# A change to a kernel

A Trainium2 kernel in raw Bass. Each change is traced through the code before it is run; then its result is given, and at the end why.

## The kernel

This version passes the check below. Parts that the changes do not touch are left out, as marked.

~~~python
from contextlib import ExitStack
import concourse.bass as bass
from concourse import mybir
F32 = mybir.dt.float32
BF16 = mybir.dt.bfloat16
ALU = mybir.AluOpType
ACT = mybir.ActivationFunctionType
AX = mybir.AxisListType
P = 128
BANK = 512
MASKED = -1e30
GN_EPS = 1e-5
LN_EPS = 1e-5
class Batch:
    def __init__(self, register, offset):
        self.register = register
        self.offset = offset
        self.number = offset if register is None else register + offset if offset else register
        self.is_first = register is None and offset == 0
class Signal:
    def __init__(self, ctx, nc, name, per, base=0):
        self.sem = ctx.enter_context(nc.semaphore(name))
        self.per = per
        self.base = base
    def at(self, batch, count):
        constant = self.base + batch.offset * self.per + count
        return constant if batch.register is None else batch.register * self.per + constant
def mamba_attention_moe(nc, x, W_in, conv_w, conv_b, W_x, W_dt, b_dt, A_log, D, W_out, gn_gamma, gn_beta,
                        w_attn, w_proj, router_w, router_b, expert_w, expert_b, out):
    B, C, HH, WW = x.shape
    T = HH * WW
    DI = W_in.shape[1] // 2
    R = W_dt.shape[0]
    NS = (W_x.shape[1] - R) // 2
    E = router_w.shape[1]
    H = 8
    DH = C // H
    G = 4
    CG = C // G
    TB = T // P
    NH = T // BANK
    QB = BANK // P
    CH = P // NS
    NJ = DI // CH
    NG = 4
    JG = NJ // NG
    GW = P // NG
    SCALE = float(DH) ** -0.5
    K1 = C + 32
    KQ = 9 * DH + 3
    QUAD = 4
# ... lines 52 to 54 left out
    q_parts_dram = nc.dram_tensor("q_parts_dram", (3, C, T), BF16, kind="Internal").ap()
    k_parts_dram = nc.dram_tensor("k_parts_dram", (5, C, T), BF16, kind="Internal").ap()
    t1_dram = nc.dram_tensor("t1_dram", (B, P, TB * C), F32, kind="Internal").ap()
    zeros_dram = nc.dram_tensor("zeros_dram", (3, 4, T), BF16, kind="Internal").ap()
    max_parts_dram = nc.dram_tensor("max_parts_dram", (3 * H, T), BF16, kind="Internal").ap()
    with ExitStack() as ctx:
        def sb(name, shape, dt=F32):
            return ctx.enter_context(nc.sbuf_tensor(name, shape, dt))
        ps = ctx.enter_context(nc.psum_tensor("ps", [P, 8, BANK], F32))
        def banks(n, k=1):
            return ps[:, n:n + k, :].rearrange("p a b -> p (a b)")
# ... lines 66 to 151 left out
        weights_in = ctx.enter_context(nc.semaphore("weights_in"))
        masks_built = ctx.enter_context(nc.semaphore("masks_built"))
        dve_setup = ctx.enter_context(nc.semaphore("dve_setup"))
        pe_setup = ctx.enter_context(nc.semaphore("pe_setup"))
        act_setup = ctx.enter_context(nc.semaphore("act_setup"))
        pool_chain = ctx.enter_context(nc.semaphore("pool_chain"))
        zeros_set = ctx.enter_context(nc.semaphore("zeros_set"))
        zeros_out = ctx.enter_context(nc.semaphore("zeros_out"))
        LOADS = 21
        a_spread_ready = ctx.enter_context(nc.semaphore("a_spread_ready"))
        setup_dmas = [0]
        with nc.Block() as block:
            @block.sync
            def _(sp):
                sp.wait_ge(dve_setup, 5)
                def load(dst, src, strided=False):
                    sp.dma_start(dst, src, allow_slow_non_contiguous=strided).then_inc(weights_in, 16)
                    setup_dmas[0] += 1
# ... lines 170 to 191 left out
                sp.wait_ge(zeros_set, 1)
                sp.dma_start(zeros_dram[:, :, :], q_stack[64:67, 0:QUAD, :]).then_inc(zeros_out, 16)
            @block.vector
            def _(dve):
# ... lines 196 to 236 left out
            def _(act):
                act.wait_ge(weights_in, 16 * LOADS)
                act.activation(a_exp, a_log, ACT.Exp).then_inc(act_setup, 1)
            @block.tensor
            def _(pe):
                pe.wait_ge(weights_in, 16 * LOADS)
                pe.matmul(ps[:, 0, 0:DI], w_x_dt_t[:, :], w_dt[:, :], start=True, stop=True).then_inc(pe_setup, 1)
                pe.wait_ge(a_spread_ready, 1)
                pe.matmul(ps[:, 1, 0:NJ], a_spread.rearrange("p n e -> p (n e)"), chunk_of, start=True, stop=True)\
                  .then_inc(pe_setup, 1)
# ... lines 247 to 249 left out
                def then(ins):
                    ins.then_inc(pool_chain, 1)
                    step[0] += 1
                    pool.wait_ge(pool_chain, step[0])
                def diagonal(tile, pattern, base, fill=1.0, op=ALU.not_equal, mult=1):
                    then(pool.affine_select(out=tile, in_=tile, pattern=pattern, compare_op=op, fill=fill,
                                            base=base, channel_multiplier=mult))
                then(pool.memset(state_sum[:, :], 0.0))
                then(pool.memset(fold[:, :, :], 0.0))
                for n in range(NS):
                    diagonal(state_sum[:, :], [[-1, CH]], -CH * n)
                then(pool.memset(chunk_of, 1.0))
                diagonal(chunk_of, [[-CH, NJ]], 0, 0.0, ALU.is_ge)
                diagonal(chunk_of, [[CH, NJ]], CH - 1, 0.0, ALU.is_ge, -1)
                pool.sem_inc(masks_built, 1)
                then(pool.memset(ident[:, :], 0.0))
                then(pool.memset(ident_bf[:, :], 0.0))
                diagonal(ident[:, :], [[-1, P]], 0)
                diagonal(ident_bf[:, :], [[-1, P]], 0)
                then(pool.memset(pick[:, :, :, :], 0.0))
                for part_row in range(3):
                    diagonal(pick[:, :, :, :], [[-CH, JG], [0, NS], [-1, CH]], -32 * part_row)
                then(pool.memset(mask_q[:, :], 0.0))
                diagonal(mask_q[:, :], [[-1, P]], 0, MASKED, ALU.is_ge)
                then(pool.memset(mask_k[:, :], 0.0))
                diagonal(mask_k[:, :], [[1, P]], 0, MASKED, ALU.is_ge, -1)
                then(pool.memset(group_mean[:, :, :], 1.0 / CG))
                diagonal(group_mean[:, :, :], [[-CG, G], [0, CG]], 0, 0.0, ALU.is_ge)
                diagonal(group_mean[:, :, :], [[CG, G], [0, CG]], CG - 1, 0.0, ALU.is_ge, -1)
        def signal(name, per, base=0):
            return Signal(ctx, nc, name, per, base)
        SCORE_STEPS = [(i, h, 2 if i < QB else 1) for quad in range(H // QUAD) for i in range(TB)
                       for h in range(quad * QUAD, (quad + 1) * QUAD, 2 if i < QB else 1)]
        NSCORE = len(SCORE_STEPS)
        GROUPS = [(quad, half) for quad in range(H // QUAD) for half in range(NH)]
        KEY_STEPS = [(n, quad, half, j) for n, (quad, half) in enumerate(GROUPS) for j in range(QB * (half + 1))]
        NKEY = len(KEY_STEPS)
        LAST_STEP = [max(s for s, ks in enumerate(KEY_STEPS) if ks[0] == n) for n in range(len(GROUPS))]
        LAG = 2
        UNITS = 2 * NJ
        UNITS_IN = (2, 2, 2, 1, 0, 2, 2, 0, 2, 1, 2, 1, 1, 1, 2, 1, 0, 0, 1, 1, 2, 1, 1, 2, 0, 1, 0, 1)
        FOLDS = ((0, 0, 13), (0, 1, 13), (1, 0, 18), (1, 1, 19))
        TURNS = ((1, "attn_t", 0), (1, "attn_t", 1), (2, "proj", 0), (8, "xn_t", 0), (9, "xn_t", 1),
                 (11, "router", 0), (13, "expert", 0), (15, "expert", 1), (16, "expert", 2), (16, "expert", 3),
                 (19, "expert", 4), (20, "expert", 5), (22, "expert", 6), (22, "expert", 7), (26, "out_t", 0),
                 (27, "out_t", 1))
        VARIANCE_AT, SCALE_AT, GATES_AT = 3, 6, 12
        BEFORE = len(UNITS_IN) - NKEY
        assert sum(UNITS_IN) == UNITS
        ROUNDS = [(n - BEFORE if n >= BEFORE else None, list(range(sum(UNITS_IN[:n]), sum(UNITS_IN[:n + 1]))),
                   [(kind, index) for at, kind, index in TURNS if at == n]) for n in range(len(UNITS_IN))]
        ACC = 4
        RING = (0, 1, 5, 6, 7)
        x_in = signal("x_in", 32)
        residual_in = signal("residual_in", 16)
        t1_stored = signal("t1_stored", 16)
# ... lines 306 to 308 left out
        qk_parts_out = signal("qk_parts_out", 16 * 8)
        stacks_in = [signal(f"stacks_in_{quad}", 16 * 7) for quad in range(2)]
        max_t_out = signal("max_t_out", 16)
        max_in = signal("max_in", 16)
# ... lines 313 to 327 left out
        max_t_ps = signal("max_t_ps", 1)
        weights_ps = signal("weights_ps", QUAD * NKEY)
        values_added = signal("values_added", NKEY)
        heads_t_ps = signal("heads_t_ps", len(GROUPS))
# ... lines 332 to 392 left out
        held = {name: ctx.enter_context(nc.semaphore(f"held_{name}")) for name in ("pe", "dve", "sp")}
        def hold(engine, name):
            engine.sem_inc(held[name])
        def chunk(k):
            g, q = k % NG, k // NG
            return g, q, JG * g + q
        def halves(n):
            return slice(n * BANK, (n + 1) * BANK)
        def tokens(i):
            return slice(i * P, (i + 1) * P)
        def tokens_by_channels(bank):
            return banks(bank).rearrange("p (i c) -> p i c", c=C)
        def pipeline(engine, program):
            depth = 4
            for t in range(B + depth):
                program(*(Batch(None, t - k) if 0 <= t - k < B else None for k in range(depth + 1)))
# ... lines 409 to 427 left out
        def ring_places(c, b, f):
            return {user: n for n, user in enumerate(ring_users(c, b, f))}
        def bank_read(user, c, b, f):
            kind, n = user
            return {"dt": (decayed, c), "u": (driven, c), "scores": (exped, b), "heads": (attn_ready, b),
                    "attn_t": (attn_t_copied, f), "proj": (t2_ready, f), "xn_t": (xnt_copied[1], f),
                    "router": (gate_centred, f), "expert": (weighted, f), "out_t": (x_out_copied, f)}[kind] + (n + 1,)
        def scale(engine, n, batch):
            engine.tensor_tensor(xn[:, n, :, :], xcen[:, n, :, :],
                                 ln_s[:, n, 4, :].unsqueeze(2).to_broadcast([P, TB, C]), ALU.mult)\
                  .then_inc(xn_ready[n].sem, 1)
        with nc.Block() as block:
            @block.sync
            def _(sp):
                def program(a, c, p, b, f):
# ... lines 443 to 466 left out
                    if p:
# ... lines 468 to 471 left out
                        if not p.is_first:
                            for quad in range(2):
                                sp.wait_ge(stacks_in[quad].sem, stacks_in[quad].at(p, 0))
                                hold(sp, "sp")
                        for r, parts in enumerate((qk_high, qk_mid, qk_low)):
# ... lines 477 to 490 left out
                    if p:
                        sp.wait_ge(qk_parts_out.sem, qk_parts_out.at(p, 16 * 8))
                        hold(sp, "sp")
                        for quad in range(2):
                            if b:
                                last_step = LAST_STEP[NH * quad + NH - 1]
                                sp.wait_ge(weights_ps.sem, weights_ps.at(b, QUAD * (last_step + 1)))
                                hold(sp, "sp")
                            heads = slice(quad * QUAD, (quad + 1) * QUAD)
                            sp.wait_ge(zeros_out, 16)
                            sp.dma_start(q_stack[KQ - 3:KQ, heads, :], zeros_dram[:, :, :])\
                              .then_inc(stacks_in[quad].sem, 16)
                            for shift in range(3):
                                rows = slice(3 * DH * shift, 3 * DH * (shift + 1))
                                for stack, src in ((q_stack, q_parts_dram[0:3, :, :]),
                                                   (k_stack, k_parts_dram[shift:shift + 3, :, :])):
                                    sp.dma_start(stack[rows, heads, :],
                                                 src.rearrange("a (d h) t -> (a d) h t", h=H)[:, heads, :])\
                                      .then_inc(stacks_in[quad].sem, 16)
                    if f:
                        sp.wait_ge(x_out_copied.sem, x_out_copied.at(f, NH))
# ... lines 512 to 516 left out
            def _(pool):
                pool.sem_inc(out_stored.sem, out_stored.base)
                def inverse_root(n, batch):
                    pool.wait_ge(ln_var[n].sem, ln_var[n].at(batch, 1))
                    pool.tensor_tensor(ln_s[:, n, 4, :], ln_s[:, n, 3, :], minus_half[:, :], ALU.pow)\
                        .then_inc(ln_rstd[n].sem, 1)
                def program(_, c, p, b, f):
                    def gate_y():
                        pool.wait_ge(skipped.sem, skipped.at(p, 1))
                        pool.tensor_tensor(y, y_skip, z_gate[:, :], ALU.mult).then_inc(y_ready.sem, 1)
                    def group_inverse_root():
                        pool.wait_ge(gn_chain.sem, gn_chain.at(p, 7))
                        pool.tensor_tensor(gn_v[:, 1:2], gn_v[:, 0:1], minus_half[0:C, 0:1], ALU.pow)\
                            .then_inc(gn_rstd.sem, 1)
                    def add_residual():
                        pool.wait_ge(gn_gated.sem, gn_gated.at(p, 1))
                        pool.wait_ge(residual_in.sem, residual_in.at(p, 16))
                        pool.tensor_tensor(x1, x1, residual[:, :], ALU.add).then_inc(x1_ready.sem, 1)
                    def add_softplus():
                        pool.wait_ge(softplus_steps.sem, softplus_steps.at(c, 3))
                        pool.wait_ge(relued.sem, relued.at(c, 1))
                        pool.tensor_tensor(dt, relu, softplus_a, ALU.add).then_inc(dt_ready.sem, 1)
                    def make_u():
                        pool.wait_ge(dt_ready.sem, dt_ready.at(c, 1))
                        pool.tensor_tensor(u, dt, xc[:, :], ALU.mult).then_inc(u_ready.sem, 1)
                    def less_high(n):
                        pool.wait_ge(high_parts.sem, high_parts.at(c, n + 1))
                        pool.tensor_tensor(rest[:, n, :], (dt, u)[n], part[3 * n], ALU.subtract)\
                            .then_inc(rests.sem, 1)
                    def less_mid(n):
                        pool.wait_ge(mid_parts.sem, mid_parts.at(c, n + 1))
                        pool.tensor_tensor(part[3 * n + 2], rest[:, n, :], part[3 * n + 1], ALU.subtract)\
                            .then_inc(low_parts.sem, 1)
                    def normalise_first():
                        inverse_root(0, p)
                        pool.wait_ge(ln_rstd[0].sem, ln_rstd[0].at(p, 1))
                        scale(pool, 0, p)
                    def qk_less_mid():
                        pool.wait_ge(qk_mid.sem, qk_mid.at(p, 1))
                        pool.tensor_tensor(qk_part[2], rest_qk, qk_part[1], ALU.subtract).then_inc(qk_low.sem, 1)
                    for batch, work in ((p, gate_y), (p, group_inverse_root), (c, add_softplus), (c, make_u),
                                        (p, add_residual), (c, lambda: less_high(0)), (p, normalise_first),
                                        (c, lambda: less_high(1)), (c, lambda: less_mid(0)),
                                        (c, lambda: less_mid(1)), (p, qk_less_mid)):
                        if batch:
                            work()
                    if c:
                        pool.wait_ge(c_copied.sem, c_copied.at(c, 1))
                        if p:
                            pool.wait_ge(qk_parts_out.sem, qk_parts_out.at(p, 16 * 8))
                    for k in range(NJ):
                        if c:
                            pool.wait_ge(scanned.sem, scanned.at(c, k + 1))
                            if k >= 2 * NG:
                                pool.wait_ge(folded.sem, folded.at(c, NH * (k // NG - 1)))
                            pool.tensor_tensor(read[:, k % (2 * NG), :], state[:, k % 2, :], c_rep[:, :], ALU.mult)\
                                .then_inc(read_out.sem, 1)
                        if f and k == 1:
                            inverse_root(1, f)
                pipeline(pool, program)
            @block.scalar
            def _(act):
                def program(_, c, p, b, f):
                    def silu_argument():
                        act.wait_ge(conv_ps.sem, conv_ps.at(c, NH))
                        act.activation(silu_h, banks(0, 2), ACT.Identity, bias=conv_bias[:, :])\
                           .then_inc(silu_parts.sem, 1)
                        act.activation(silu_t, banks(0, 2), ACT.Tanh, bias=conv_bias[:, :])\
                           .then_inc(silu_parts.sem, 1)
                    def gate_tanh():
                        act.wait_ge(z_ps.sem, z_ps.at(c, NH))
                        act.activation(z_tanh, banks(0, 2), ACT.Tanh).then_inc(z_tanh_done.sem, 1)
                    def group_norm():
                        act.wait_ge(gn_bias.sem, gn_bias.at(p, 1))
                        act.activation(gn_h, banks(2, 2)[0:C, :], ACT.Identity, bias=gn_v[:, 4:5],
                                       scale=gn_v[:, 2:3]).then_inc(gn_parts.sem, 1)
                        act.activation(gn_t, banks(2, 2)[0:C, :], ACT.Tanh, bias=gn_v[:, 4:5],
                                       scale=gn_v[:, 2:3]).then_inc(gn_parts.sem, 1)
                    def softplus_start():
                        act.wait_ge(dt_ps.sem, dt_ps.at(c, NH))
                        act.activation(softplus_a, banks(0, 2), ACT.Abs, bias=dt_bias[:, :])\
                           .then_inc(softplus_steps.sem, 1)
                        act.activation(relu, banks(0, 2), ACT.Relu, bias=dt_bias[:, :]).then_inc(relued.sem, 1)
                        act.wait_ge(softplus_steps.sem, softplus_steps.at(c, 1))
                        act.activation(softplus_b, softplus_a, ACT.Exp, scale=-1.0).then_inc(softplus_steps.sem, 1)
                    def softplus_end():
                        act.wait_ge(softplus_steps.sem, softplus_steps.at(c, 2))
                        act.activation(softplus_a, softplus_b, ACT.Ln, bias=1.0).then_inc(softplus_steps.sem, 1)
                    def square(n, batch):
                        act.wait_ge(centred[n].sem, centred[n].at(batch, 1))
                        act.activation(xn[:, n, :, :], xcen[:, n, :, :], ACT.Square).then_inc(squared[n].sem, 1)
                    def take_t1():
                        square(0, p)
                        if not p.is_first:
                            act.wait_ge(t1_stored.sem, t1_stored.at(p, 0))
                        act.copy(t1[:, :, :], tokens_by_channels(2)).then_inc(t1_copied.sem, 1)
                    def take_xn_t():
                        act.wait_ge(xnt_ps[0].sem, xnt_ps[0].at(p, NH))
                        if b:
                            act.wait_ge(v_ps.sem, v_ps.at(b, 1))
                        act.copy(xn_t[0:C, 0, :], banks(2, 2)[0:C, :]).then_inc(xnt_copied[0].sem, 1)
                    def take_b():
                        act.wait_ge(bc_ps.sem, bc_ps.at(c, NH))
                        act.copy(b_rep[:, :], banks(0, 2)).then_inc(b_copied.sem, 1)
                    def take_c():
                        act.wait_ge(bc_ps.sem, bc_ps.at(c, 2 * NH))
                        act.copy(c_rep[:, :], banks(0, 2)).then_inc(c_copied.sem, 1)
                    def high(n):
                        ready, src = ((dt_ready, dt), (u_ready, u))[n]
                        act.wait_ge(ready.sem, ready.at(c, 1))
                        act.copy(part[3 * n], src).then_inc(high_parts.sem, 1)
                    def mid(n):
                        act.wait_ge(rests.sem, rests.at(c, n + 1))
                        act.copy(part[3 * n + 1], rest[:, n, :]).then_inc(mid_parts.sem, 1)
                    def high_qk():
                        act.wait_ge(qk_ps.sem, qk_ps.at(p, NH))
                        act.copy(qk_part[0], banks(2, 2)).then_inc(qk_high.sem, 1)
                    def mid_qk():
                        act.wait_ge(qk_rest.sem, qk_rest.at(p, 1))
                        act.copy(qk_part[1], rest_qk).then_inc(qk_mid.sem, 1)
                    for batch, work in ((c, silu_argument), (c, gate_tanh), (c, softplus_start), (p, group_norm),
                                        (c, softplus_end), (c, take_b), (c, lambda: high(0)), (c, take_c),
                                        (p, take_t1), (p, take_xn_t), (c, lambda: high(1)), (c, lambda: mid(0)),
                                        (p, high_qk), (c, lambda: mid(1)), (p, mid_qk)):
                        if batch:
                            work()
                    places = ring_places(c, b, f)
                    def bank_of(user):
                        return banks(RING[places[user] % len(RING)])
                    def decay_unit(k2):
                        k, h = k2 // 2, k2 % 2
                        act.wait_ge(dt_rep.sem, dt_rep.at(c, k2 + 1))
                        if k >= 2:
                            act.wait_ge(scanned.sem, scanned.at(c, k - 1))
                        j = chunk(k)[2]
                        act.activation(decay[:, k % 2, halves(h)], bank_of(("dt", k2)), ACT.Exp,
                                       scale=a_scale[:, j:j + 1])\
                           .then_inc(decayed.sem, 1)
                    def take_turn(turn):
                        kind, n = turn
                        from_bank = bank_of(turn)[0:C, :]
                        if kind == "attn_t":
                            act.wait_ge(attn_t_ps.sem, attn_t_ps.at(f, n + 1))
                            act.copy(attn_t[:, halves(n)], from_bank).then_inc(attn_t_copied.sem, 1)
                        elif kind == "proj":
                            square(1, f)
                        elif kind == "xn_t":
                            act.wait_ge(xnt_ps[1].sem, xnt_ps[1].at(f, n + 1))
# ... lines 665 to 672 left out
                    def copy_sums(n):
                        act.wait_ge(values_added.sem, values_added.at(b, LAST_STEP[n] + 1))
                        if n >= 2:
                            act.wait_ge(heads_t_ps.sem, heads_t_ps.at(b, n - 1))
                        act.copy(acc_sb[:, n % 2, :], banks(ACC)).then_inc(acc_copied.sem, 1)
                    def softmax_step(s, heads):
                        n, quad, half, j = KEY_STEPS[s]
                        w = BANK - max(0, j * P - half * BANK)
                        for hq in heads:
                            e = QUAD * s + hq
                            act.wait_ge(weights_ps.sem, weights_ps.at(b, e + 1))
                            if hq == 0 and s >= 2:
                                act.wait_ge(values_added.sem, values_added.at(b, s - 1))
                            act.activation(probs[:, e % (2 * QUAD), 0:w], bank_of(("scores", e))[:, 0:w],
                                           ACT.Exp, scale=SCALE).then_inc(exped.sem, 1)
                    if c:
                        act.wait_ge(low_parts.sem, low_parts.at(c, 2))
                    for s, units, turns in ROUNDS:
                        if b and s is not None:
                            softmax_step(s, range(QUAD - 1))
                        if c and units:
                            decay_unit(units[0])
# ... lines 695 to 708 left out
            def _(dve):
                def program(_, c, p, b, f):
                    def gate_scan():
                        dve.wait_ge(folded.sem, folded.at(p, NH * JG))
                        dve.scalar_tensor_tensor(y_skip, xc[:, :], d_skip[:, :], banks(2, 2), ALU.mult, ALU.add)\
                           .then_inc(skipped.sem, 1)
                    def take_values():
                        if not b.is_first:
                            dve.wait_ge(values_added.sem, values_added.at(b, 0))
                        dve.wait_ge(v_ps.sem, v_ps.at(b, 1))
                        dve.tensor_copy(v_aug[:, :, :, 0:DH], banks(0).rearrange("p (i h d) -> p i h d", h=H, d=DH))\
                           .then_inc(v_copied.sem, 1)
                    def channel_statistics():
                        dve.wait_ge(out_ps.sem, out_ps.at(p, NH))
                        for h in range(NH):
                            dve.bn_stats(gn_stats[:, h, :], ps[0:C, 2 + h, :]).then_inc(gn_chain.sem, 1)
                        dve.wait_ge(gn_chain.sem, gn_chain.at(p, 2))
                        hold(dve, "dve")
                        dve.bn_aggr(gn_mv[:, :], gn_stats[:, :, :]).then_inc(gn_chain.sem, 1)
                        dve.wait_ge(gn_chain.sem, gn_chain.at(p, 3))
                        dve.scalar_tensor_tensor(gn_mv[:, 1:2], gn_mv[:, 0:1], gn_mv[:, 0:1], gn_mv[:, 1:2],
                                                 ALU.mult, ALU.add).then_inc(gn_chain.sem, 1)
                    mean, mean_sq = gn_group[:, 0:1], gn_group[:, 1:2]
                    def group_variance():
                        dve.wait_ge(gn_ps.sem, gn_ps.at(p, 1))
                        dve.tensor_copy(gn_group[:, :], ps[C:2 * C, 2, 0:2]).then_inc(gn_chain.sem, 1)
                        dve.wait_ge(gn_chain.sem, gn_chain.at(p, 5))
                        dve.scalar_tensor_tensor(gn_v[:, 3:4], mean, mean, mean_sq, ALU.mult, ALU.subtract)\
                           .then_inc(gn_chain.sem, 1)
                        dve.wait_ge(gn_chain.sem, gn_chain.at(p, 6))
                        dve.tensor_scalar(gn_v[:, 0:1], gn_v[:, 3:4], -1.0, GN_EPS, ALU.mult, ALU.add)\
                           .then_inc(gn_chain.sem, 1)
                    def group_scale():
                        dve.wait_ge(gn_rstd.sem, gn_rstd.at(p, 1))
                        dve.tensor_tensor(gn_v[:, 2:3], gn_v[:, 1:2], gn_gamma_half[:, :], ALU.mult)\
                           .then_inc(gn_chain.sem, 1)
                        dve.wait_ge(gn_chain.sem, gn_chain.at(p, 8))
                        dve.scalar_tensor_tensor(gn_v[:, 3:4], mean, gn_v[:, 2:3], gn_beta_half[:, :],
                                                 ALU.mult, ALU.subtract).then_inc(gn_chain.sem, 1)
                        dve.wait_ge(gn_chain.sem, gn_chain.at(p, 9))
                        dve.tensor_scalar(gn_v[:, 4:5], gn_v[:, 3:4], -1.0, None, ALU.mult)\
                           .then_inc(gn_bias.sem, 1)
                    def gate_group_norm():
                        dve.wait_ge(gn_parts.sem, gn_parts.at(p, 2))
                        dve.scalar_tensor_tensor(x1, gn_t, 1.0, gn_h, ALU.add, ALU.mult).then_inc(gn_gated.sem, 1)
                    def convolved():
                        dve.wait_ge(silu_parts.sem, silu_parts.at(c, 2))
                        if p:
                            dve.wait_ge(skipped.sem, skipped.at(p, 1))
                        dve.scalar_tensor_tensor(xc[:, :], silu_t, 1.0, silu_h, ALU.add, ALU.mult)\
                           .then_inc(xc_ready.sem, 1)
                    def centre(n, batch, src):
                        dve.tensor_reduce(ln_s[:, n, 0, :], src, AX.X, ALU.add).then_inc(ln_chain[n].sem, 1)
                        dve.wait_ge(ln_chain[n].sem, ln_chain[n].at(batch, 1))
                        dve.tensor_scalar(ln_s[:, n, 1, :], ln_s[:, n, 0, :], 1.0 / C, None, ALU.mult)\
                           .then_inc(ln_chain[n].sem, 1)
                        dve.wait_ge(ln_chain[n].sem, ln_chain[n].at(batch, 2))
                        dve.tensor_tensor(xcen[:, n, :, :], src,
                                          ln_s[:, n, 1, :].unsqueeze(2).to_broadcast([P, TB, C]), ALU.subtract)\
                           .then_inc(centred[n].sem, 1)
                    def variance(n, batch):
                        dve.wait_ge(squared[n].sem, squared[n].at(batch, 1))
                        dve.tensor_reduce(ln_s[:, n, 2, :], xn[:, n, :, :], AX.X, ALU.add)\
                           .then_inc(ln_chain[n].sem, 1)
                        dve.wait_ge(ln_chain[n].sem, ln_chain[n].at(batch, 3))
                        dve.tensor_scalar(ln_s[:, n, 3, :], ln_s[:, n, 2, :], 1.0 / C, LN_EPS, ALU.mult, ALU.add)\
                           .then_inc(ln_var[n].sem, 1)
                    def centre_first():
                        dve.wait_ge(t1_ps.sem, t1_ps.at(p, 1))
                        centre(0, p, tokens_by_channels(2))
                    def qk_less_high():
                        dve.wait_ge(qk_high.sem, qk_high.at(p, 1))
                        dve.tensor_tensor(rest_qk, banks(2, 2), qk_part[0], ALU.subtract).then_inc(qk_rest.sem, 1)
                    def gated():
                        dve.wait_ge(z_tanh_done.sem, z_tanh_done.at(c, 1))
                        if p:
                            dve.wait_ge(y_ready.sem, y_ready.at(p, 1))
                        dve.scalar_tensor_tensor(z_gate[:, :], z_tanh, 1.0, banks(0, 2), ALU.add, ALU.mult)\
                           .then_inc(z_ready.sem, 1)
                    def row_maxima(s):
                        i, h0, nh = SCORE_STEPS[s]
                        dve.wait_ge(scores_ps.sem, scores_ps.at(b, s + 1))
                        scores = banks(4 + 2 * (s % 2), 2).rearrange("p (h k) -> p h k", h=nh)
                        dve.tensor_reduce(row_max[:, i, h0:h0 + nh], scores[:, :, 0:P * (i + 1)], AX.X, ALU.max,
                                          negate=True).then_inc(row_maxed.sem, 1)
                    beside = (
                        (3, p, gate_scan), (5, c, convolved), (8, c, gated),
                        (12, p, channel_statistics), (14, p, group_variance), (17, p, group_scale),
                        (22, p, gate_group_norm), (26, b, take_values), (28, p, centre_first),
                        (29, p, lambda: variance(0, p)), (41, p, qk_less_high))
                    for s in range(NSCORE):
                        for at, batch, work in beside:
                            if at == s and batch:
                                work()
                        if b:
                            row_maxima(s)
                    if b:
                        dve.wait_ge(row_maxed.sem, row_maxed.at(b, NSCORE))
                        dve.tensor_copy(max_parts[:, :, 0, :], row_max[:, :, :]).then_inc(max_chain.sem, 1)
                        dve.wait_ge(max_chain.sem, max_chain.at(b, 1))
                        dve.tensor_tensor(max_rest[:, :, :], row_max[:, :, :], max_parts[:, :, 0, :], ALU.subtract)\
                           .then_inc(max_chain.sem, 1)
                        dve.wait_ge(max_chain.sem, max_chain.at(b, 2))
                        dve.tensor_copy(max_parts[:, :, 1, :], max_rest[:, :, :]).then_inc(max_chain.sem, 1)
                        dve.wait_ge(max_chain.sem, max_chain.at(b, 3))
                        dve.tensor_tensor(max_parts[:, :, 2, :], max_rest[:, :, :], max_parts[:, :, 1, :],
                                          ALU.subtract).then_inc(max_parts_ready.sem, 1)
                    places = ring_places(c, b, f)
                    def bank_of(user):
                        return banks(RING[places[user] % len(RING)])
                    def take_max_t():
                        dve.wait_ge(max_t_ps.sem, max_t_ps.at(b, 1))
                        dve.tensor_copy(max_t[:, :], banks(ACC).bitcast(BF16)[0:3 * H, :])\
                           .then_inc(max_t_copied.sem, 1)
                    def scan(k):
                        dve.wait_ge(decayed.sem, decayed.at(c, 2 * k + 2))
                        dve.wait_ge(driven.sem, driven.at(c, 2 * k + 2))
                        if k >= 2:
                            dve.wait_ge(read_out.sem, read_out.at(c, k - 1))
                        dve.tensor_tensor_scan(state[:, k % 2, :], decay[:, k % 2, :], drive[:, k % 3, :], 0.0,
                                               ALU.mult, ALU.add).then_inc(scanned.sem, 1)
                    def drive_unit(k2):
                        k, h = k2 // 2, k2 % 2
                        dve.wait_ge(u_rep.sem, u_rep.at(c, k2 + 1))
                        if k >= 3:
                            dve.wait_ge(scanned.sem, scanned.at(c, k - 2))
                        dve.tensor_tensor(drive[:, k % 3, halves(h)], bank_of(("u", k2)), b_rep[:, halves(h)],
                                          ALU.mult)\
                           .then_inc(driven.sem, 1)
                        if h == 0 and k > 0:
                            scan(k - 1)
                    def divide_heads(n):
                        quad, half = GROUPS[n]
                        dve.wait_ge(heads_t_ps.sem, heads_t_ps.at(b, n + 1))
                        if f and n == 0:
                            dve.wait_ge(attn_t_ps.sem, attn_t_ps.at(f, NH))
                        heads = bank_of(("heads", n)).rearrange("p (i h d) -> p i h d", i=QB, d=GW)
                        blocks, hs = slice(half * QB, (half + 1) * QB), slice(quad * QUAD, (quad + 1) * QUAD)
                        dve.reciprocal(den[:, blocks, hs], heads[:, :, :, DH]).then_inc(den_ready.sem, 1)
                        dve.wait_ge(den_ready.sem, den_ready.at(b, n + 1))
                        out_heads = attn[:, blocks, :].rearrange("p i (h d) -> p i h d", d=DH)[:, :, hs, :]
                        dve.tensor_tensor(out_heads, heads[:, :, :, 0:DH],
                                          den[:, blocks, hs].unsqueeze(3).to_broadcast([P, QB, QUAD, DH]),
                                          ALU.mult).then_inc(attn_ready.sem, 1)
                    (shifted, ex, is_1, count_1, first, left, is_2, count_2, both, gate) = (
# ... lines 854 to 856 left out
                    def then(ins):
                        step[0] += 1
                        ins.then_inc(gate_chain.sem, 1)
                        dve.wait_ge(gate_chain.sem, gate_chain.at(f, step[0]))
                    def flat(t):
                        return t.rearrange("p i e -> p (i e)")
                    def per_expert(t):
                        return t.unsqueeze(2).to_broadcast([P, TB, E])
# ... lines 865 to 914 left out
                    def scale_second():
                        dve.wait_ge(ln_rstd[1].sem, ln_rstd[1].at(f, 1))
                        scale(dve, 1, f)
# ... lines 918 to 940 left out
            def _(pe):
                def program(_, c, p, b, f):
                    def project(weights, src, bank, h, rows=P):
                        return pe.matmul(ps[0:rows, bank + h, :], weights, src[:, halves(h)], start=True, stop=True)
                    def to_channels(src, blocks, dst):
                        for n, i in enumerate(blocks):
                            last = pe.transpose(dst[0:C, tokens(n)], src[:, i, :], ident[:, :])
                        return last
                    def by_tokens(src, weights, dst, width):
                        for i in range(TB):
                            last = pe.matmul(dst[:, i * width:(i + 1) * width], src[:, tokens(i)], weights,
                                             start=True, stop=True)
                        return last
                    def fold_round(batch, q, h):
                        pe.wait_ge(read_out.sem, read_out.at(batch, NG * (q + 1)))
                        for g in range(NG):
                            k = NG * q + g
                            last = pe.matmul(ps[GW * g:GW * (g + 1), 2 + h, :], fold[:, q, :],
                                             read[:, k % (2 * NG), halves(h)], start=(q == 0), stop=(q == JG - 1))
                        last.then_inc(folded.sem, 1)
                    def last_folds(n):
                        fold_round(p, JG - 2 + n // NH, n % NH)
                    def value_projection(_):
                        if c:
                            pe.wait_ge(c_copied.sem, c_copied.at(c, 1))
                        by_tokens(xn_t[:, 0, :], w_v[:, :], banks(0), C).then_inc(v_ps.sem, 1)
                    def out_projection(h):
                        pe.wait_ge(y_ready.sem, y_ready.at(p, 1))
                        project(w_out[:, :], y, 2, h, C).then_inc(out_ps.sem, 1)
                    def group_mean_product(_):
                        pe.wait_ge(gn_chain.sem, gn_chain.at(p, 4))
                        hold(pe, "pe")
                        pe.matmul(ps[C:2 * C, 2, 0:2], group_mean[:, :, :].rearrange("p g c -> p (g c)"), gn_mv[:, :],
                                  start=True, stop=True).then_inc(gn_ps.sem, 1)
                    def x1_to_tokens(_):
                        pe.wait_ge(x1_ready.sem, x1_ready.at(p, 1))
                        hold(pe, "pe")
                        for i in range(TB):
                            last = pe.transpose(banks(2)[:, i * C:(i + 1) * C], x1[:, tokens(i)], ident[0:C, 0:C])
                        last.then_inc(t1_ps.sem, 1)
                    def xn_to_channels(h):
                        pe.wait_ge(t1_copied.sem, t1_copied.at(p, 1))
                        pe.wait_ge(xn_ready[0].sem, xn_ready[0].at(p, 1))
                        hold(pe, "pe")
                        to_channels(xn[:, 0, :, :], range(h * QB, (h + 1) * QB), banks(2 + h))\
                            .then_inc(xnt_ps[0].sem, 1)
                    def qk_projection(h):
                        pe.wait_ge(xnt_copied[0].sem, xnt_copied[0].at(p, 1))
                        project(w_qk[:, :], xn_t[:, 0, :], 2, h).then_inc(qk_ps.sem, 1)
                    def convolution(h):
                        pe.wait_ge(x_in.sem, x_in.at(c, 32))
                        project(w_conv[:, :], xs, 0, h).then_inc(conv_ps.sem, 1)
                    def gate_projection(h):
                        pe.wait_ge(silu_parts.sem, silu_parts.at(c, 2))
                        project(w_z[:, :], xs, 0, h).then_inc(z_ps.sem, 1)
                    def dt_before_bias(h):
                        pe.wait_ge(xc_ready.sem, xc_ready.at(c, 1))
                        pe.wait_ge(z_ready.sem, z_ready.at(c, 1))
                        project(w_dt_full[:, :], xc, 0, h).then_inc(dt_ps.sem, 1)
                    def b_product(h):
                        pe.wait_ge(relued.sem, relued.at(c, 1))
                        project(w_bc[:, 0, :, :].rearrange("p n e -> p (n e)"), xc, 0, h).then_inc(bc_ps.sem, 1)
                    def c_product(h):
                        pe.wait_ge(b_copied.sem, b_copied.at(c, 1))
                        project(w_bc[:, 1, :, :].rearrange("p n e -> p (n e)"), xc, 0, h).then_inc(bc_ps.sem, 1)
                    def score_step(s):
                        i, h0, nh = SCORE_STEPS[s]
                        if s >= 2:
                            pe.wait_ge(row_maxed.sem, row_maxed.at(b, s - 1))
                        for hh in range(nh):
                            for h in range(i // QB + 1):
                                bank = 4 + 2 * (s % 2) + hh + h
                                diagonal = h == i // QB
                                w = P * (i % QB + 1) if diagonal else BANK
                                last = pe.matmul(ps[:, bank, 0:w], q_stack[:, h0 + hh, tokens(i)],
                                                 k_stack[:, h0 + hh, h * BANK:h * BANK + w],
                                                 start=True, stop=not diagonal)
                                if diagonal:
                                    last = pe.matmul(ps[:, bank, w - P:w], ident_bf[:, :], mask_q[:, :],
                                                     start=False, stop=True)
                        last.then_inc(scores_ps.sem, 1)
                    beside = (
                        ((1, 2), c, convolution), ((1, 2, 2, 3), p, last_folds), ((5, 6), c, gate_projection),
                        ((9, 10), p, out_projection), ((11, 12), c, dt_before_bias),
                        ((14,), p, group_mean_product), ((17, 18), c, b_product), ((20, 21), c, c_product),
                        ((24,), b, value_projection), ((26,), p, x1_to_tokens), ((33, 34), p, xn_to_channels),
                        ((37, 38), p, qk_projection))
                    for s in range(NSCORE):
                        for steps, batch, work in beside:
                            for n, at in enumerate(steps):
                                if at == s and batch:
                                    work(n)
                        if b:
                            if s % (NSCORE // 2) == 0:
                                quad = s // (NSCORE // 2)
                                pe.wait_ge(stacks_in[quad].sem, stacks_in[quad].at(b, 16 * 7))
                                if s == 0 and not b.is_first:
                                    pe.wait_ge(acc_copied.sem, acc_copied.at(b, 0))
                            score_step(s)
                    def turn_maxima():
                        pe.wait_ge(max_parts_ready.sem, max_parts_ready.at(b, 1))
                        for i in range(TB):
                            last = pe.transpose(banks(ACC).bitcast(BF16)[0:3 * H, tokens(i)],
                                                max_parts[:, i, :, :].rearrange("p r h -> p (r h)"), ident_bf[:, :])
                        last.then_inc(max_t_ps.sem, 1)
                    def replicate(k2, bank, rows):
                        g, q, _ = chunk(k2 // 2)
                        return pe.matmul(bank, pick[:, q, :, :].rearrange("p n e -> p (n e)"),
                                         rows[:, g, halves(k2 % 2)], start=True, stop=True)
                    places = ring_places(c, b, f)
                    users = list(places)
                    def free_bank(user):
                        place = places[user]
                        bank = RING[place % len(RING)]
                        if place >= len(RING):
                            read_by, batch, count = bank_read(users[place - len(RING)], c, b, f)
                            pe.wait_ge(read_by.sem, read_by.at(batch, count))
                        elif b and bank > ACC:
                            pe.wait_ge(row_maxed.sem, row_maxed.at(b, NSCORE))
                        return banks(bank)
                    def unit(k2):
                        if k2 == 0:
                            pe.wait_ge(dt_rows_in.sem, dt_rows_in.at(c, 16 * 3 * NG))
                            pe.wait_ge(c_copied.sem, c_copied.at(c, 1))
                        replicate(k2, free_bank(("dt", k2)), dt_rows).then_inc(dt_rep.sem, 1)
                        if k2 == 0:
                            pe.wait_ge(u_rows_in.sem, u_rows_in.at(c, 16 * 3 * NG))
                        replicate(k2, free_bank(("u", k2)), u_rows).then_inc(u_rep.sem, 1)
                    def take_turn(turn):
                        kind, n = turn
                        half_blocks = range(n * QB, (n + 1) * QB)
                        bank = free_bank(turn)
                        if turn == users[0]:
# ... lines 1074 to 1110 left out
                    def add_values(s):
                        n, quad, half, j = KEY_STEPS[s]
                        lo = max(0, j * P - half * BANK)
                        pe.wait_ge(exped.sem, exped.at(b, QUAD * (s + 1)))
                        if n > 0 and j == 0:
                            pe.wait_ge(acc_copied.sem, acc_copied.at(b, n))
                        for hq in range(QUAD):
                            last = pe.matmul(ps[GW * hq:GW * (hq + 1), ACC, lo:BANK],
                                             v_aug[:, j, quad * QUAD + hq, :],
                                             probs[:, (QUAD * s + hq) % (2 * QUAD), 0:BANK - lo],
                                             start=(j == 0), stop=(j == QB * (half + 1) - 1))
                        last.then_inc(values_added.sem, 1)
                    def heads_to_tokens(n):
                        pe.wait_ge(acc_copied.sem, acc_copied.at(b, n + 1))
                        bank = free_bank(("heads", n))
                        for i in range(QB):
                            last = pe.transpose(bank[:, tokens(i)], acc_sb[:, n % 2, tokens(i)],
                                                ident[:, :])
                        last.then_inc(heads_t_ps.sem, 1)
# ... lines 1130 to 1165 left out
                    for read_by, (batch, count) in last_read.items():
                        pe.wait_ge(read_by.sem, read_by.at(batch, count))
                pipeline(pe, program)
_INS = ["x", "L0_conv_W_in", "L0_conv_conv_w", "L0_conv_conv_b", "L0_conv_W_x", "L0_conv_W_dt", "L0_conv_b_dt",
        "L0_conv_A_log", "L0_conv_D", "L0_conv_W_out", "L0_conv_gn_gamma", "L0_conv_gn_beta", "L1_attn_w_attn",
        "L1_attn_w_proj", "L1_ffn_router_w", "L1_ffn_router_b", "L1_ffn_expert_w", "L1_ffn_expert_b"]
def kernel(**inputs):
# ... lines 1173 to 1177 left out
    for name in _INS:
        a = np.ascontiguousarray(inputs[name])
        arrays[f"in_{name}"] = a
        args.append(nc.dram_tensor(f"in_{name}", a.shape, mybir.dt.from_np(a.dtype), kind="ExternalInput").ap())
    out = nc.dram_tensor("out", inputs["x"].shape, F32, kind="ExternalOutput").ap()
# ... lines 1183 to 1186 left out
~~~

## The check

Each version is built for the chip and then run in the instruction-level simulator with its race detector on. The run must end, and the outputs must be finite and agree with the reference within bounds. A version can fail by a data race, a semaphore race, a deadlock, NaN or inf, wrong values, a read of memory that it has not written, or a refusal by the build. The simulator fills memory that was never written with NaN and refuses most reads of bytes that still belong to an earlier tile.

## Change 1, to the kernel above

~~~diff
--- before.py
+++ after.py
@@ -278,7 +278,7 @@
                 diagonal(group_mean[:, :, :], [[CG, G], [0, CG]], CG - 1, 0.0, ALU.is_ge, -1)
         def signal(name, per, base=0):
             return Signal(ctx, nc, name, per, base)
-        SCORE_STEPS = [(i, h, 2 if i < QB else 1) for quad in range(H // QUAD) for i in range(TB)
+        SCORE_STEPS = [(i, h, 2 if i < QB else 1) for quad in range(H // QUAD) for i in reversed(range(TB))
                        for h in range(quad * QUAD, (quad + 1) * QUAD, 2 if i < QB else 1)]
         NSCORE = len(SCORE_STEPS)
         GROUPS = [(quad, half) for quad in range(H // QUAD) for half in range(NH)]
@@ -555,8 +555,8 @@
                         pool.wait_ge(qk_mid.sem, qk_mid.at(p, 1))
                         pool.tensor_tensor(qk_part[2], rest_qk, qk_part[1], ALU.subtract).then_inc(qk_low.sem, 1)
                     for batch, work in ((p, gate_y), (p, group_inverse_root), (c, add_softplus), (c, make_u),
-                                        (p, add_residual), (c, lambda: less_high(0)), (p, normalise_first),
-                                        (c, lambda: less_high(1)), (c, lambda: less_mid(0)),
+                                        (c, lambda: less_high(0)), (p, add_residual), (c, lambda: less_high(1)),
+                                        (c, lambda: less_mid(0)), (p, normalise_first),
                                         (c, lambda: less_mid(1)), (p, qk_less_mid)):
                         if batch:
                             work()
@@ -634,10 +634,10 @@
                     def mid_qk():
                         act.wait_ge(qk_rest.sem, qk_rest.at(p, 1))
                         act.copy(qk_part[1], rest_qk).then_inc(qk_mid.sem, 1)
-                    for batch, work in ((c, silu_argument), (c, gate_tanh), (c, softplus_start), (p, group_norm),
-                                        (c, softplus_end), (c, take_b), (c, lambda: high(0)), (c, take_c),
-                                        (p, take_t1), (p, take_xn_t), (c, lambda: high(1)), (c, lambda: mid(0)),
-                                        (p, high_qk), (c, lambda: mid(1)), (p, mid_qk)):
+                    for batch, work in ((c, silu_argument), (c, gate_tanh), (c, softplus_start), (c, softplus_end),
+                                        (c, take_b), (p, group_norm), (c, take_c), (c, lambda: high(0)),
+                                        (c, lambda: high(1)), (c, lambda: mid(0)), (p, take_t1),
+                                        (c, lambda: mid(1)), (p, take_xn_t), (p, high_qk), (p, mid_qk)):
                         if batch:
                             work()
                     places = ring_places(c, b, f)
@@ -792,10 +792,10 @@
                         dve.tensor_reduce(row_max[:, i, h0:h0 + nh], scores[:, :, 0:P * (i + 1)], AX.X, ALU.max,
                                           negate=True).then_inc(row_maxed.sem, 1)
                     beside = (
-                        (3, p, gate_scan), (5, c, convolved), (8, c, gated),
-                        (12, p, channel_statistics), (14, p, group_variance), (17, p, group_scale),
-                        (22, p, gate_group_norm), (26, b, take_values), (28, p, centre_first),
-                        (29, p, lambda: variance(0, p)), (41, p, qk_less_high))
+                        (5, c, convolved), (6, p, gate_scan), (10, c, gated),
+                        (13, p, channel_statistics), (15, p, group_variance), (17, p, group_scale),
+                        (23, p, gate_group_norm), (25, b, take_values), (27, p, centre_first),
+                        (29, p, lambda: variance(0, p)), (38, p, qk_less_high))
                     for s in range(NSCORE):
                         for at, batch, work in beside:
                             if at == s and batch:
@@ -1020,11 +1020,11 @@
                                                      start=False, stop=True)
                         last.then_inc(scores_ps.sem, 1)
                     beside = (
-                        ((1, 2), c, convolution), ((1, 2, 2, 3), p, last_folds), ((5, 6), c, gate_projection),
-                        ((9, 10), p, out_projection), ((11, 12), c, dt_before_bias),
-                        ((14,), p, group_mean_product), ((17, 18), c, b_product), ((20, 21), c, c_product),
-                        ((24,), b, value_projection), ((26,), p, x1_to_tokens), ((33, 34), p, xn_to_channels),
-                        ((37, 38), p, qk_projection))
+                        ((1, 2), c, convolution), ((2, 3, 4, 5), p, last_folds), ((6, 7), c, gate_projection),
+                        ((10, 11), p, out_projection), ((12, 13), c, dt_before_bias),
+                        ((15,), p, group_mean_product), ((17, 18), c, b_product), ((21, 22), c, c_product),
+                        ((24,), b, value_projection), ((26,), p, x1_to_tokens), ((32, 33), p, xn_to_channels),
+                        ((35, 36), p, qk_projection))
                     for s in range(NSCORE):
                         for steps, batch, work in beside:
                             for n, at in enumerate(steps):
~~~

### Trace

1. The diff, hunk by hunk.
   - `SCORE_STEPS`: block index `i` now runs 7 down to 0 in each quad. It touches PSUM banks 4 to 7, `row_max`, `scores_ps` and `row_maxed`.
   - GpSimd work order: `less_high(0)` precedes `add_residual`, and `normalise_first` follows `less_mid(0)`. It touches `rest`, `part`, `x1`, `xn` and their semaphores.
   - ScalarE work order: `group_norm` moves after `take_b`, `take_c` precedes `high(0)`, and `take_t1` and `take_xn_t` move later. It touches banks 0 to 3.
   - VectorE `beside`: `gate_scan` moves from 3 to 6, while `convolved` stays at 5. `gated` moves 8 to 10, and the others shift by a step or a few. It touches `skipped`, `xc`, `z_gate` and banks 0 to 3.
   - TensorE `beside`: folds go to 2..5, gate projection to 6,7, out projection to 10,11, dt to 12,13, the group mean to 15, c to 21,22, xn to 32,33 and qk to 35,36.

2. Score steps. The code uses `QB` = 4, `QUAD` = 4 and blocks 0..7 (masks and banks imply T = 1024). Each quad has 16 steps with `nh` = 1 for i = 7..4, then 8 with `nh` = 2 for i = 3..0, so `NSCORE` is still 48 and `s % 24 == 0` still marks a quad start.
   - At s=0, i=7: `bank = 4 + 2 * (s % 2) + hh + h` gives banks 4 and 5, w = 512 and `P * (7 % 4 + 1)` = 512. The reduce reads `0:P * (i + 1)` = 1024 columns, all written.
   - At s=16, i=3: banks 4 and 5 hold one head each, w = 512, and the reduce reads 0:512 of each.
   - At s=47, i=0: banks 6 and 7, 128 columns written and read.
   - Could the reuse of a bank pair outrun its reader? Step s waits `row_maxed.at(b, s - 1)`, which is the completion of reduce s-2, on the same parity. Each output column of `row_max` is written once. This hunk closes.

3. First full program with a `c`. `program(*(Batch(None, t - k) ...))` gives at t=1: a=1 if it exists, c=0, p=b=f=None. All p work is skipped.
   - ScalarE order is silu, gate, softplus start and end, `take_b`, `take_c`, `high(0)`, `high(1)`, `mid(0)`, `mid(1)`.
   - GpSimd order is `add_softplus`, `make_u`, `less_high(0)`, `less_high(1)`, `less_mid(0)`, `less_mid(1)`.
   - Can these block? `high(0)` needs `dt_ready`, from `add_softplus`, which needs softplus step 3 and `relued`. `less_high(1)` needs `high_parts` 2, from `high(1)`, which needs `u_ready`. `mid(0)` needs `rests` 1. `less_mid(0)` needs `mid_parts` 1. No cycle.
   - Does `take_c` before `high(0)` block? It needs `bc_ps` 4, from `c_product`, which needs `b_copied`, from the preceding `take_b`. Closed.
   - `convolved` at t=1 has p None, so `if p:` skips its second wait. The t=1 pass gets through this part.

4. t=2, where c = batch 1 and p = batch 0. The question is whether VectorE can pass step 5. The loop runs s = 0..47 and, at each s, every entry whose `at == s`. The first hit is s=5, `convolved`, with:
   `dve.wait_ge(silu_parts.sem, silu_parts.at(c, 2))`
   `if p: dve.wait_ge(skipped.sem, skipped.at(p, 1))`.
   The increment of `skipped` is in `gate_scan`: `dve.scalar_tensor_tensor(y_skip, xc[:, :], ..., banks(2, 2), ...).then_inc(skipped.sem, 1)`. That is a VectorE instruction, and its entry is now `(6, p, gate_scan)`.

5. Values. `at` returns `base + batch.offset * per + count`, so for p = batch 0 the target is base + 1. Increments before this point: at t=0 and t=1 p is None, so `gate_scan` never ran. The count is one short of the target. No other printed instruction increments `skipped`; GpSimd's `gate_y` only waits on it. A nonzero base would raise the target by the same amount as its starting increment, so it would not help.

6. Could the queue pass the wait? The `gate_scan` instruction stands later in VectorE's own program. The Trainium skill's PSUM page states that the VectorE queue is strict FIFO, and each engine has one program counter, so an instruction behind an unmet wait is never reached. The wait in `convolved` is met only by an instruction behind it on the same engine. In the old order, 3 came before 5, and the wait was for an already issued instruction. It guards `xc`: `gate_scan` reads batch 0's `xc` and `convolved` overwrites it.

7. Does anything else release it? `silu_parts` is reachable: TensorE issues both convolutions by step 2, and with b None at t=2 no score step intervenes. ScalarE then runs `silu_argument`. The folds at 2..5 need `read_out` of batch 0, already produced in the t=1 pass, so `folded` becomes ready too. Yet `gate_scan` is never reached. Other engines then stall: TensorE at `out_projection` on `y_ready`, GpSimd at `gate_y` on `skipped`, ScalarE at `softplus_start` on `dt_ps`.

8. Does the case arise? Both c and p exist at one t when B >= 2. B is `x.shape[0]`, not printed as a number, but `pipeline` with five overlapped batches and `if not p.is_first` branches serve several batches. With B = 1 the wait would be skipped.

9. Remaining places, briefly. VectorE `gated` at 10 waits `y_ready.at(p, 1)`, which needs `gate_scan` at 6, so that pair alone would be ordered. `group_norm` after `take_b` waits `gn_bias`, from `group_scale` at 17. `take_b` needs `bc_ps` 2, from TensorE steps 17 and 18. With b active, TensorE step 18 needs `row_maxed` up to reduce 15 from the preceding `score_step(17)`, which VectorE issues before its step 17. No new cycle appears there. `mid(1)` after `take_t1` lets GpSimd reach `normalise_first` after `less_mid(0)`, which needs only `mid(0)`. `xn_ready` then does not hang on `mid(1)`.
   Aliases of `y_skip`, `silu_h`, `relu`, `part` and `xs` lie in left out lines 66 to 151, so overlap between buffers there cannot be judged. Parts of the `gates`, `ring_users` and `take_turn` lines are also left out.

10. Weighing. The self-wait of VectorE at t=2 is certain on every schedule with at least two batches. Any buffer overlap from the reordered work that involves p could only appear in the same pass, and the c-only pass before it shows no new conflict in the printed lines. The forecast is that the run stops with VectorE waiting on `skipped` for an increment of its own later instruction, and the other engines behind it.

Verdict before the run: it deadlocks (chance of passing: 2 in 100).

### Result

The version deadlocked.

~~~text
DeadlockException: Deadlock detected!
simulate(): machine quiescent with 29 timeline(s) still parked — deadlock:
  core 0 I-1096: parked on SemWait { wait: SyncWait { sync_type: semaphore, id: 171, ant_name: Some("skipped"), wait_mode: sem_ge_imm, wait_value: Some(1), wait_reg: None }, receive_overhead_ns: 35 }
  core 0 I-1725: parked on SemWait { wait: SyncWait { sync_type: semaphore, id: 123, ant_name: Some("dt_ps"), wait_mode: sem_ge_imm, wait_value: Some(4), wait_reg: None }, receive_overhead_ns: 8 }
[cut]
~~~

## Trying a fix

Steps 4 to 6 found it: I-1096 waits for `skipped` at least 1 for batch 0. I-1725 is `softplus_start`, `dt_ps` at 2 + 2 = 4 for batch 1, behind it. The rest is cut. A repair must issue `gate_scan` before `convolved`; placing both at 6 does.

~~~diff
--- before.py
+++ after.py
@@ -793,5 +793,5 @@
                                           negate=True).then_inc(row_maxed.sem, 1)
                     beside = (
-                        (5, c, convolved), (6, p, gate_scan), (10, c, gated),
+                        (6, p, gate_scan), (6, c, convolved), (10, c, gated),
                         (13, p, channel_statistics), (15, p, group_variance), (17, p, group_scale),
                         (23, p, gate_group_norm), (25, b, take_values), (27, p, centre_first),
~~~

Within step 6 VectorE takes the entries as listed, so `gate_scan` increments `skipped` before `convolved` waits. TensorE's last fold at 5 needs only earlier reductions, and `xc_ready` is first needed at 12, so no new cycle appears. The guard on `xc` stays. The remaining risk is the reordered ScalarE and GpSimd work: buffers likely shared in left-out lines, such as `rest` or `part` with the group norm's, could now race. Chance of passing: 72 in 100.

The patched version passed the check.

The pass confirms that listing `gate_scan` before `convolved` cures the deadlock; the patched version was not run on a chip. The risk of shared buffers in left-out lines was a guess, and no race appeared. `convolved` gives up one step. Two remarks: `gate_y` also waits for `skipped` at 1 and the message names no engine, so the message does not say by name which of the two waits I-1096 is; the last fold also waits for `read_out.at(batch, NG * (q + 1))`.

## Why change 1 failed

An instruction behind an unmet wait on its own engine is never reached; this rests on the code's order and on the Trainium skill's PSUM page, which states that the VectorE queue is strict FIFO. Before the change, `(3, p, gate_scan)` stood ahead of `(5, c, convolved)`, so the increment was already issued. A chip would hang as well (not run).

The trace in hindsight. The forecast was right, and steps 4 to 6 decided it. Step 7's stall of ScalarE on `dt_ps` appears in the message. Step 1 is false in a side detail: "the others shift by a step or a few" does not hold for `group_scale`, which stays at 17, nor for `variance`, which stays at 29. The result settles step 8's doubt, since `convolved` issues its wait on `skipped` only with at least two batches, and step 5's doubt about the base, since the value 1 puts it at 0. Step 9 left buffer aliases open because their lines are left out; the deadlock said nothing of them, but the patched version passed with the reordered ScalarE and GpSimd work in place, and the check found no race there. Step 2's T = 1024 was inferred, not printed.

To carry over. When a change moves entries in a per-engine schedule that overlaps batches, check for each wait whose increment comes from the same engine that the incrementing entry still runs first, in the earliest pass where both batches exist.
